# A change to a kernel

A Trainium2 kernel in raw Bass. Each change is traced through the code before it is run; then its result is given, and at the end why.

## The inputs

The reference program's inputs, by name, type and shape:

~~~text
x: float32 [625, 512]
src: int32 [20000]
dst: int32 [20000]
edge_weight: float32 [20000]
node_vec: float32 [625]
L0_gnn_W0_1: float32 [512, 512]
L0_gnn_W1_1: float32 [512, 512]
L0_gnn_b1: float32 [512]
L0_gnn_W0_2: float32 [512, 512]
L0_gnn_W1_2: float32 [512, 512]
L0_gnn_b2: float32 [512]
L0_mix_Wq: float32 [512, 512]
L0_mix_bq: float32 [512]
L0_mix_Wk: float32 [512, 512]
L0_mix_bk: float32 [512]
L0_mix_Wv: float32 [512, 512]
L0_mix_bv: float32 [512]
L0_mix_Wo: float32 [512, 512]
L0_mix_bo: float32 [512]
L0_mix_temperature: float32 [1]
L0_ffn_w_gate: float32 [1408, 512]
L0_ffn_w_up: float32 [1408, 512]
L0_ffn_w_down: float32 [512, 1408]
L1_gnn_W: float32 [1024, 512]
L1_gnn_b: float32 [512]
L1_mix_Wq: float32 [512, 512]
L1_mix_Wkv: float32 [1024, 512]
L1_ffn_Wg: float32 [512, 8]
L1_ffn_W1: float32 [8, 512, 1024]
L1_ffn_b1: float32 [8, 1024]
L1_ffn_W2: float32 [8, 1024, 512]
L1_ffn_b2: float32 [8, 512]
L2_gnn_W1: float32 [512, 1024]
L2_gnn_att_src1: float32 [4, 256]
L2_gnn_att_dst1: float32 [4, 256]
L2_gnn_b1: float32 [1024]
L2_gnn_W2: float32 [1024, 1024]
L2_gnn_att_src2: float32 [4, 256]
L2_gnn_att_dst2: float32 [4, 256]
L2_gnn_b2: float32 [1024]
L2_gnn_fcW: float32 [1024, 512]
L2_gnn_fcb: float32 [512]
L2_mix_Wq: float32 [512, 512]
L2_mix_Wk: float32 [512, 512]
L2_mix_Wv: float32 [512, 512]
L2_mix_Wo: float32 [512, 512]
L2_mix_omega_q: float32 [64, 64]
L2_mix_omega_k: float32 [64, 64]
L2_ffn_Wr: float32 [15, 512]
L2_ffn_br: float32 [15]
L2_ffn_W1: float32 [16, 512, 2048]
L2_ffn_b1: float32 [16, 2048]
L2_ffn_W2: float32 [16, 2048, 512]
L2_ffn_b2: float32 [16, 512]
L3_gnn_weight: float32 [512, 512]
L3_mix_Wq: float32 [512, 512]
L3_mix_bq: float32 [512]
L3_mix_Wk: float32 [512, 512]
L3_mix_bk: float32 [512]
L3_mix_Wv: float32 [512, 512]
L3_mix_bv: float32 [512]
L3_mix_Wo: float32 [512, 512]
L3_mix_bo: float32 [512]
L3_mix_W1: float32 [512, 128]
L3_mix_b1: float32 [128]
L3_mix_W2: float32 [128, 512]
L3_mix_b2: float32 [512]
L3_mix_g1: float32 [512]
L3_mix_be1: float32 [512]
L3_mix_g2: float32 [512]
L3_mix_be2: float32 [512]
L3_ffn_w_up: float32 [128, 512]
L3_ffn_w_down: float32 [512, 128]
~~~

## The kernel

This version passes the check below. Parts that the changes do not touch are left out, as marked.

~~~python
from contextlib import ExitStack
import numpy as np
import concourse.bass as bass
from concourse import mybir
ALU = mybir.AluOpType
ACT = mybir.ActivationFunctionType
AX = mybir.AxisListType
F32 = mybir.dt.float32
F16 = mybir.dt.float16
BF16 = mybir.dt.bfloat16
F32R = mybir.dt.float32r
I32 = mybir.dt.int32
U32 = mybir.dt.uint32
NODES = 625
ROWS = 125
TILES = NODES // ROWS
DIM = 512
CH = DIM // 128
HALVES = [(0, 313), (313, NODES)]
# ... lines 20 to 24 left out
EDGE_TILES = EDGES // ROWS
# ... lines 26 to 34 left out
TOPC = TOP1 // 2
# ... lines 36 to 38 left out
EXP2, FF2 = 16, 2048
# ... lines 40 to 45 left out
        self.sem, self.count = sem, 0
# ... lines 47 to 70 left out
def product(rows, terms, cols=None, at=0):
    return ("sum", rows, at, cols, terms)
def turned(rows, cols, source, ident, at=0):
    return ("turn", rows, at, cols, (source, ident))
def fill(nc, bank, products):
    for kind, rows, at, cols, terms in products:
# ... lines 77 to 87 left out
def chunk(c):
    return slice(c * 128, (c + 1) * 128)
# ... lines 90 to 109 left out
        for sem in held:
# ... lines 111 to 125 left out
    def nth(self, name):
        return self.names.index(name) + 1
class RowNorm:
    def __init__(self, core, sb, signal, ones, src, dst, eps=1e-5):
        self.core, self.src, self.dst, self.eps = core, src, dst, eps
# ... lines 131 to 138 left out
        self.rows_normed = signal("rows_normed")
    def on_vector(self, dve):
        nc, done, y, q = self.core.nc, self.core.vector_done, self.y[:, :], self.q[:, :]
        def step(last):
            last.then_inc(done.sem, 1)
            dve.wait_ge(done.sem, done.up())
# ... lines 145 to 166 left out
    def __init__(self, core, sb, signal, ones, src, dst, groups, eps=1e-5, like=None):
        self.core, self.src, self.dst, self.groups, self.eps, self.ones = core, src, dst, groups, eps, ones
# ... lines 169 to 177 left out
        self.rows_normed = signal("rows_normed")
# ... lines 179 to 183 left out
        def step(last):
            last.then_inc(done.sem, 1)
            dve.wait_ge(done.sem, done.up())
# ... lines 187 to 207 left out
    def __init__(self, core, sb, signal, src, dst, groups, before=None, eps=1e-5):
        self.core, self.src, self.dst, self.groups, self.eps = core, src, dst, groups, eps
# ... lines 210 to 228 left out
        def step(last):
            last.then_inc(done.sem, 1)
            dve.wait_ge(done.sem, done.up())
# ... lines 232 to 239 left out
        step(nc.vector.scalar_tensor_tensor(out=q, in0=y, scalar=-0.5, in1=ve, op0=ALU.mult, op1=ALU.mult))
        step(nc.vector.tensor_tensor(q, q, y, ALU.mult))
        step(nc.vector.scalar_tensor_tensor(out=y, in0=q, scalar=1.5, in1=y, op0=ALU.add, op1=ALU.mult))
# ... lines 243 to 256 left out
def aligned(at):
    return (at + 31) // 32 * 32
# ... lines 259 to 262 left out
def layer0(core, c, d):
# ... lines 264 to 269 left out
    FT = FFN0 // 128
    GROUPS0 = CH * FT
    STAGE = TILES * DIM // 2
    with ExitStack() as ctx:
# ... lines 274 to 282 left out
        b1 = sb("b1", [128, CH])
        temp = sb("temp", [ROWS, 1])
        signal = signals(nc, ctx, "a0_")
        sem = {n: signal(n) for n in [
            "constants_made", "x_landed0", "x_landed1", "src_landed", "dst_landed", "rows_landed", "weight_landed", "node_landed",
            "targets_made", "wq_landed", "wk_landed", "wv_landed", "w11_landed", "w01_landed", "w12_landed", "wo_landed", "w02_landed",
            "moments_taken", "roots_taken", "normed", "iotas_cast", "least_taken", "spread_filled",
            "spans_known", "steps_known", "tables_made", "scalar_filled", "scalar_freed", "summed", "added", "stored",
            "scaled", "biased", "squashed", "flows_known", "exponents_done", "weighed", "scaled_h", "bias_landed", "vector_filled",
# ... lines 292 to 299 left out
        with ExitStack() as early:
# ... lines 301 to 346 left out
            def load_step(engine, steps, n):
# ... lines 348 to 352 left out
                else:
                    shifts.append(engine.value_load(step_i[k:k + 1, 0:1], min_val=-EDGE_TILES * WINDOWS - 1,
                                                    max_val=EDGE_TILES))
# ... lines 356 to 527 left out
                    def step(last):
                        last.then_inc(done.sem, 1)
                        dve.wait_ge(done.sem, done.up())
# ... lines 531 to 675 left out
        H = sb2("H", [128, 3 * CH * NODES])
# ... lines 677 to 683 left out
        hT = H[:, 0:FT * NODES].rearrange("p (f n) -> p f n", f=FT)
# ... lines 685 to 709 left out
        norm = GroupNorm(core, Scope(nc, ctx, "a0n_"), lambda name: signal("f0_" + name), c.ones[0:ROWS, 0:1], c.x, c.xn,
                         [(0, TILES - 1), (TILES - 1, TILES)])
# ... lines 712 to 714 left out
        before = len(for_scalar.names)
        for_scalar, for_vector = Turns([core.bank(j) for j in range(4)]), Turns([core.bank(4 + j) for j in range(4)])
# ... lines 717 to 935 left out
                def step(last):
                    last.then_inc(done.sem, 1)
                    dve.wait_ge(done.sem, done.up())
# ... lines 939 to 944 left out
                def tt(out, a, b, op):
                    step(nc.vector.tensor_tensor(s[out][:, :], s[a][:, :], s[b][:, :], op))
                def ts(out, a, s1, s2, op0, op1):
                    step(nc.vector.tensor_scalar(s[out][:, :], s[a][:, :], s1, s2, op0, op1))
                dve.wait_ge(sem["small_landed"], 48)
# ... lines 950 to 1115 left out
def layer1_attention(core, c, d, ahead):
    nc = core.nc
    EPS = 1e-6
    with ExitStack() as ctx:
# ... lines 1120 to 1137 left out
        sem = {n: signal(n) for n in [
            "scalar_filled", "scalar_freed", "vector_filled", "vector_freed", "cleared", "wk_landed", "wv_landed",
            "wq_landed", "w_landed", "b_landed", "low_made", "exponents_done", "mapped", "kv_made", "divided",
            "weights_saved", "gate_landed", "gat_landed", "att1_landed", "att2_landed", "att_folded"]}
        stage_landed = [signal(f"stage_landed{k}") for k in range(CH)]
        norm = GroupNorm(core, sb, signal, c.ones[0:ROWS, 0:1], c.x, c.xn, [(0, TILES - 1), (TILES - 1, TILES)])
        for_scalar = Turns([core.bank(j) for j in range(4)])
        for_vector = Turns([core.bank(j) for j in c.degrees + [j for j in range(4, BANKS) if j not in c.degrees]])
        pieces = [("k", t, 0, DIM) for t in range(TILES)] + [("q", m, a, e) for m in range(CH) for a, e in HALVES]
        with nc.Block() as block:
# ... lines 1148 to 1152 left out
            def _(pe):
# ... lines 1154 to 1169 left out
                def gather(m):
                    for a, e in HALVES:
                        for_dve(("mean", m, a), [product(128, [(c.xn[:, s, chunk(m)], c.CT[:, s, a:e])
                                                               for s in range(TILES)], e - a)])
# ... lines 1174 to 1259 left out
            def _(dve):
                done = core.vector_done
                def step(last):
                    last.then_inc(done.sem, 1)
                    dve.wait_ge(done.sem, done.up())
# ... lines 1265 to 1269 left out
                def cut_low(n):
                    kind, i, a, e = pieces[n]
                    rows = ROWS if kind == "k" else 128
# ... lines 1273 to 1277 left out
                def put_high(n):
                    kind, i, a, e = pieces[n]
                    rows = ROWS if kind == "k" else 128
# ... lines 1281 to 1401 left out
def layer1_ffn(core, c, d, ahead):
    nc = core.nc
    FT = FF1 // 128
    with ExitStack() as ctx:
# ... lines 1406 to 1408 left out
        b1 = sb("b1", [128, EXP1, FT])
        b2 = sb("b2", [128, EXP1, CH])
        S = sb("S", [ROWS, TILES, EXP1])
# ... lines 1412 to 1415 left out
        place = sb("place", [ROWS, TOP1])
# ... lines 1417 to 1420 left out
        xgT = sb("xgT", [128, CH, TOP1])
        hT = sb("hT", [128, FT, TOP1])
        oT = sb("oT", [128, CH, TOP1])
        rows = sb("rows", [TOPC, 2, 2, DIM])
# ... lines 1425 to 1440 left out
        sem = {n: signal(n) for n in [
            "scalar_filled", "scalar_freed", "vector_filled", "vector_freed", "place_made", "less_max", "exponents_done",
            "shares_known", "ranked", "chosen", "b1_landed", "b2_landed", "w1_landed0", "w1_landed1",
            "w2_landed0", "w2_landed1", "rows_stored", "rows_got0", "rows_got1", "rows_added", "loops_added",
            "xn_stored", "picked", "indexed", "rows_in0", "rows_in1"]}
        norm = GroupNorm(core, sb, signal, c.ones[0:ROWS, 0:1], c.x, c.xn, [(0, 3), (3, TILES)])
# ... lines 1447 to 1450 left out
        for_scalar, for_vector = Turns([core.bank(j) for j in range(4)]), Turns([core.bank(4 + j) for j in range(4)])
        with nc.Block() as block:
            @block.tensor
            def _(pe):
# ... lines 1455 to 1471 left out
                def gather(e):
                    if e < BY_PRODUCT:
                        pe.wait_ge(sem["chosen"], e + 1)
                        for k in range(CH):
                            for_act(("gather", e, k), [product(128, [(c.xn[:, t, chunk(k)], P[:, e % 2, t, :])
                                                                     for t in range(TILES)], TOP1)])
                        return
                    pe.wait_ge(sem[f"rows_in{e % 2}"], 32 * fetches(e))
                    for i in range(2):
                        for_act(("gather", e, i), [turned(128, TOPC, rows_in[:, e % 2, i, chunk(k)],
                                                          c.ident[0:TOPC, 0:TOPC], at=128 * k) for k in range(CH)])
# ... lines 1483 to 1498 left out
                def turn(e):
# ... lines 1500 to 1684 left out
            def _(dve):
                done = core.vector_done
                def step(last):
                    last.then_inc(done.sem, 1)
                    dve.wait_ge(done.sem, done.up())
# ... lines 1690 to 1695 left out
                def order(e):
# ... lines 1697 to 1720 left out
                    weights = nc.vector.scalar_tensor_tensor(out=gate[:, :, e], in0=rank[:, 0, :, e], scalar=float(TOP1),
# ... lines 1722 to 1831 left out
            def _(gp):
# ... lines 1833 to 1862 left out
                for e in range(last_expert - 1):
                    gp.wait_ge(sem["scalar_freed"], for_scalar.nth(("turn", e, 1)))
                    gp.dma_start(c.expert_rows[e * TOP1:(e + 1) * TOP1, :].rearrange("(i r) n -> r i n", r=TOPC),
                                 rows[:, e % 2, :, :]).then_inc(rows_stored[e % 2], 16)
# ... lines 1867 to 1872 left out
def layer2_attention(core, c, d, ahead):
    nc = core.nc
    EPS, CLAMP = 1e-8, 50.0
    NH = GAT_HEADS
    with ExitStack() as ctx:
# ... lines 1878 to 1890 left out
        gather = sb("gather", [128, 2 * NH])
# ... lines 1892 to 1921 left out
        sem = {n: signal(n) for n in [
            "cleared", "scalar_filled", "scalar_freed", "vector_filled", "vector_freed",
# ... lines 1924 to 1930 stand in the diff
        with nc.Block() as block:
# ... lines 1932 to 1952 left out
            def _(pe):
# ... lines 1954 to 1958 left out
                def for_dve(name, products):
                    n = for_vector.add(name)
                    if n in (2, 3):
                        pe.wait_ge(sem["carried_read"], n - 1)
# ... lines 1963 to 2127 left out
                pe.wait_ge(sem["fc_landed"], 16)
# ... lines 2129 to 2144 left out
                pe.wait_ge(sem["routes_landed"], 32)
# ... lines 2146 to 2154 left out
            def _(act):
# ... lines 2156 to 2222 left out
                                         ACT.Copy).then_inc(sem["carried_read"], 1)
# ... lines 2224 to 2282 left out
                exponents(1, 3)
# ... lines 2284 to 2293 stand in the diff
                done = core.vector_done
# ... lines 2295 to 2300 left out
                def step(last):
                    last.then_inc(done.sem, 1)
                    dve.wait_ge(done.sem, done.up())
# ... lines 2304 to 2443 left out
                for t in range(TILES + 2):
                    if t < TILES:
                        combine_tile(1, 3, t)
                    if t >= 2:
                        add_bank(t - 2, "fc")
                        dve.wait_ge(sem["vector_freed"], for_vector.met)
# ... lines 2450 to 2455 stand in the diff
# ... lines 2456 to 2468 left out
                sync.wait_ge(sem["scalar_filled"], for_scalar.nth(("q", CH - 1, HALVES[1][0])))
                get(Wm["v"], w_view(d["L2_mix_Wv"]), "wv_landed")
                sync.wait_ge(sem["scalar_filled"], for_scalar.nth(("k", CH - 1, HALVES[1][0])))
# ... lines 2472 to 2483 left out
                sync.wait_ge(sem["weights_back"], 16 * len(ROW_PARTS))
                for n, at, rows in ((0, TILES, ROWS), (NODES, 3, ROWS), (NODES + 3 * ROWS, 1, 1120 - NODES - 3 * ROWS)):
                    sync.dma_start(c.sorted_y[n:n + at * rows, :].rearrange("(t r) n -> r t n", r=rows),
                                   c.AT[0:rows, 0:at, 0:DIM]).then_inc(sem["rows_filled"], 16)
# ... lines 2488 to 2491 left out
                sync.wait_ge(sem["scalar_filled"], for_scalar.nth(("turn", 1, TILES - 1, 1)))
                ahead.load_wb(sync, 0, 1, d["L2_ffn_W2"][0][:, 1, :])
                sync.wait_ge(sem["rows_filled"], 48)
def layer2_ffn(core, c, d, ahead):
    nc = core.nc
    QT = 4
    SL = 128 // QT
    FT = FF2 // 128
    HC = FF2 // QT // 2
    NC = HC // 128
    LIST = 64
    EMPTY = 4
    COLS = EXP2 + EMPTY
    RUNS = COLS
    PLACED = 35 * SL
    TRASH = 39 * SL
    OTHERS, HEAVY = range(2)
    with ExitStack() as local:
# ... lines 2510 to 2517 left out
        xgT = part_of_spare(128, CH * SL).rearrange("p (c n) -> p c n", c=CH)
        h = part_of_spare(128, 2 * HC).rearrange("p (a n) -> p a n", a=2)
        hT = part_of_spare(128, 2 * NC * 128).rearrange("p (a c n) -> p a c n", a=2, c=NC)
        at_last = part_of_spare(128, NODES)
        part = part_of_spare(128, DIM)
        y = part_of_spare(SL, DIM)
        part_row = hT.rearrange("p a c n -> p (a c n)")[0:1, 0:7 * LIST]
        b1 = part_of_spare(128, EXP2 * FT).rearrange("p (e f) -> p e f", e=EXP2)
        b2 = part_of_spare(EXP2, DIM)
        ohT = c.xn[0:EXP2, :, :].rearrange("p t n -> p (t n)")[:, 0:NODES]
        pos = sb("pos", [ROWS, TILES], I32)
        posf = sb("posf", [ROWS, TILES])
# ... lines 2530 to 2532 left out
        heavy_i = sb("heavy_i", [1, 1], I32)
# ... lines 2534 to 2538 left out
        tab_i = sb("tab_i", [1, 7, LIST], I32)
        oh = sb("oh", [ROWS, TILES, EXP2])
        spot = sb("spot", [1, 2])
        xsT, move = c.xnT, c.CT
# ... lines 2543 to 2545 left out
        load_wa, load_wb = ahead.load_wa, ahead.load_wb
        small_landed = signal("small_landed")
        with ExitStack() as inner:
# ... lines 2549 to 2562 left out
            scal = sb2("scal", [COLS, 9])
            bodies, alone, few, mixed, body_end, runs_at, first_run, slots_c, stores_c = [scal[:, n:n + 1] for n in range(9)]
# ... lines 2565 to 2580 left out
            reach, left, single_place, wide_place, from_last, least, moved, in_mixed, in_few, gap, sooner_slots, next_line = [
                at_last[0:COLS, n * LINE:(n + 1) * LINE] for n in range(12)]
            next_row = next_line[:, 0:COLS]
            marks = sb2("marks", [COLS, 4, LINE])
            packed = part_row.rearrange("p (k n) -> p k n", k=7)
            names = ["numbers_made", "constants_made", "edges_turned", "edges_kept", "chosen", "counted", "counts_kept",
                     "score_spread", "shift_spread", "places_known", "second_chosen", "sizes_made", "columns_made",
                     "columns_spread", "table_made", "ranked", "moves_made", "sorted_filled", "sorted_freed",
                     "tokens_ready", "upper_hidden", "upper_kept", "lower_hidden", "lower_kept", "upper_turned",
                     "lower_turned", "upper_biased", "lower_biased", "upper_gelu", "lower_gelu", "summed",
                     "parts_kept", "groups_added", "y_ready", "y_stored", "y_free", "tail_known", "heavy_chosen",
                     "spread", "rows_spread", "last_marked", "rows_added"]
            sem = {n: signal(n) for n in names}
            norm = GroupNorm(core, sb2, signal, c.ones[0:ROWS, 0:1], c.x, c.xn, [(0, TILES)])
            gathered = [signal(f"gathered{t}") for t in range(TILES)]
            hid, turn = [core.bank(0), core.bank(1)], [core.bank(2), core.bank(3)]
# ... lines 2597 to 2602 stand in the diff
            edge_groups = [[(t, s) for s in range(4)] for t in range(TILES)] + [[(t, 4) for t in range(4)], [(4, 4)]]
            SLOTS_AT, VISITS_AT = 132, 132 + 4 * LIST
            of_slots = small[0:1, SLOTS_AT:VISITS_AT].rearrange("p (k n) -> p k n", k=4)
            of_visits = small[0:1, VISITS_AT:VISITS_AT + 3 * RUNS].rearrange("p (k n) -> p k n", k=3)
# ... lines 2607 to 2611 left out
            def token_at(eng, n):
                v = eng.value_load(tab_i[0:1, 0, bass.ds(n, 1)], min_val=0, max_val=2 ** 15 - 1)
                return within(v >> 4, 0, NODES)
# ... lines 2615 to 2641 left out
            def slots_of(eng):
# ... lines 2643 to 2657 stand in the diff
                        sync.wait_ge(sem["lower_hidden"], end)
                        load_wa(sync, b, 1, wa_of(e, 1))
                        sync.wait_ge(sem["summed"], end)
                        for a in range(2):
                            load_wb(sync, b, a, wb_of(e, a))
                    sync.wait_ge(sem["heavy_chosen"], 1)
# ... lines 2664 to 2671 stand in the diff
                    load(OTHERS, e, end)
                    sync.wait_ge(sem["table_made"], 1)
# ... lines 2674 to 2685 left out
                def _(pe):
# ... lines 2687 to 2711 left out
                    def spread_sizes():
# ... lines 2713 to 2720 left out
                        nc.tensor.matmul(wide[0:COLS, 64:66], sooner, V[:, 0:2], start=True, stop=True)
# ... lines 2722 to 2733 stand in the diff
                        pe.wait_ge(sem["tokens_ready"], s + 1)
                        for a, half in enumerate(["upper", "lower"]):
                            if a:
                                pe.wait_ge(wa_landed[b][1], loaded)
                            for k in range(CH):
                                for g in range(QT):
                                    last = nc.tensor.matmul(
                                        hid[a][g * SL:(g + 1) * SL, 0:HC], xgT[:, k, :], Wa[b][a][:, k, g, :],
                                        start=(k == 0), stop=(k == CH - 1))
                            last.then_inc(sem[half + "_hidden"], 1)
                    def turn_hidden(s):
                        for a, half in enumerate(["upper", "lower"]):
# ... lines 2746 to 2749 left out
                            last.then_inc(sem[half + "_turned"], 1)
# ... lines 2751 to 2762 left out
                    def spread_tables():
                        pe.wait_ge(sem["columns_made"], 1)
                        for k, terms in enumerate([[(col("slot_rows"), index), (token0, inside)],
                                                   [(col("expert"), inside)], [(col("visit"), in1)],
                                                   [(col("slot_rows"), index), (col("stored"), inside)]]):
                            for n, (of, by) in enumerate(terms):
                                nc.tensor.matmul(of_slots[:, k, :], of, by, start=(n == 0), stop=(n == len(terms) - 1))
                        for k, terms in enumerate([[(col("expert"), of_visit1), (col("expert"), of_visit3)],
                                                   [(col("end1"), of_visit1), (col("end3"), of_visit3)],
                                                   [(col("run"), of_visit3)]]):
                            for n, (of, by) in enumerate(terms):
                                last = nc.tensor.matmul(of_visits[:, k, :], of, by, start=(n == 0),
                                                        stop=(n == len(terms) - 1))
                        last.then_inc(sem["columns_spread"], 1)
# ... lines 2777 to 2781 left out
                    nc.tensor.matmul(small[0:ROWS, 464:464 + EXP2], col("shift")[0:EXP2, :].to_broadcast([EXP2, ROWS]),
                                     c.ident[0:EXP2, 0:EXP2], start=True, stop=True).then_inc(sem["spread"], 1)
                    sort(3)
# ... lines 2785 to 2801 stand in the diff
                        nc.tensor.matmul(bank[:, at_col:at_col + ROWS], posf[:, t:t + 1].to_broadcast([ROWS, 128]),
# ... lines 2803 to 2807 left out
                    nc.tensor.matmul(small[:, 256:257], final[:, :].to_broadcast([1, 128]), c.ones[0:1, 0:1], start=True,
# ... lines 2809 to 2816 stand in the diff
                    w2_before(HEAVY, 2, 16)
# ... lines 2818 to 2889 left out
                    pe.wait_ge(small_landed, 32)
# ... lines 2891 to 2893 left out
                    pe.wait_ge(sem["parts_kept"], slots)
# ... lines 2895 to 2907 left out
                    keep_busy(6)
# ... lines 2909 to 2917 stand in the diff
                            act.wait_ge(sem[half + "_hidden"], s + 2)
                            nc.scalar.activation(h[:, a, :], hid[a][:, 0:HC], ACT.Copy).then_inc(sem[half + "_kept"], 1)
# ... lines 2920 to 2922 left out
                    def gelus(s):
                        for a, half in enumerate(["upper", "lower"]):
                            act.wait_ge(sem[half + "_biased"], s + 1)
                            nc.scalar.activation(hT[:, a, :, :], hT[:, a, :, :], ACT.Gelu).then_inc(
# ... lines 2927 to 2934 left out
                    take_sorted(5)
# ... lines 2936 to 2941 stand in the diff
                        nc.scalar.activation(spot[:, 1:2], spot[:, 0:1], ACT.Gelu)
# ... lines 2943 to 2957 left out
                def _(dve):
                    done = core.vector_done
                    def step(last):
                        last.then_inc(done.sem, 1)
                        dve.wait_ge(done.sem, done.up())
                    ts, tt, stt = nc.vector.tensor_scalar, nc.vector.tensor_tensor, nc.vector.scalar_tensor_tensor
# ... lines 2964 to 3007 left out
# ... lines 3008 to 3014 stand in the diff
                    step(stt(out=scores, in0=wide[0:COLS, 72:72 + COLS], scalar=float(EXP2), in1=ids, op0=ALU.mult,
# ... lines 3016 to 3023 left out
                    nc.vector.tensor_copy(heavy_i[:, :], peak[0:1, :]).then_inc(sem["heavy_chosen"], 1)
# ... lines 3025 to 3040 left out
                    ts(real_line, ids_line, float(EXP2), None, ALU.is_lt)
                    ts(empty_line, ids_line, -float(EXP2), 0.0, ALU.add, ALU.max)
# ... lines 3043 to 3048 stand in the diff
# ... lines 3049 to 3099 left out
                    tt(full, used_c, many, ALU.subtract)
# ... lines 3101 to 3106 stand in the diff
                    step(ts(nothing, single_c, odd, 0.0, ALU.add, ALU.is_equal))
                    step(stt(out=empties, in0=nothing, scalar=2.0, in1=odd, op0=ALU.mult, op1=ALU.add))
# ... lines 3109 to 3133 left out
                    step(tt(turn_no, in_few, gap, ALU.add))
# ... lines 3135 to 3149 stand in the diff
                    ts(end_p, taken_all, 2.5, -1.25, ALU.mult, ALU.add)
# ... lines 3151 to 3166 left out
                    ts(of_visit1, ids, own(rank_line), own(marks[:, 2, :]), ALU.is_equal, ALU.mult)
                    ts(of_visit3, ids, visit3, own(listed), ALU.is_equal, ALU.mult)
# ... lines 3169 to 3174 stand in the diff
                    ts(off1, order_of, col("slot0"), None, ALU.subtract)
# ... lines 3176 to 3184 left out
                    tt(index, index1, index3, ALU.add).then_inc(sem["columns_made"], 1)
                    row0 = number[0:1, :]
                    by_16, is_last = early[0:1, :], past[0:1, :]
                    dve.wait_ge(sem["constants_made"], 1)
                    nc.vector.tensor_copy(packed[:, 3, 0:9], scal[0:1, :])
                    dve.wait_ge(sem["columns_spread"], 1)
                    ts(by_16, of_slots[:, 0, :], float(EXP2), None, ALU.mult)
                    nc.vector.tensor_copy(packed[:, 4, :], of_slots[:, 2, :])
                    ts(packed[:, 6, :], of_slots[:, 3, :], float(TRASH), None, ALU.add)
                    nc.vector.tensor_copy(packed[:, 5, 0:RUNS], of_visits[:, 0, :])
                    nc.vector.tensor_copy(packed[:, 1, 0:RUNS], of_visits[:, 1, :])
                    step(nc.vector.tensor_copy(packed[:, 2, 0:RUNS], of_visits[:, 2, :]))
# ... lines 3197 to 3202 stand in the diff
                    step(reduce(late[:, :], marked[:, :, :], AX.X, ALU.add))
                    step(tt(posf[:, :], posf[:, :], late[:, :], ALU.add))
                    ts(is_last, row0, stores_c[0:1, :], None, ALU.is_equal)
                    nc.vector.tensor_copy(pos[:, :], posf[:, :]).then_inc(sem["places_known"], 1)
                    dve.wait_ge(sem["places_known"], 1)
# ... lines 3208 to 3222 stand in the diff
                            sem["groups_added"], 1)
                        dve.wait_ge(sem["groups_added"], s * 2 + 1)
                        nc.vector.tensor_tensor(part[0:SL, :], part[0:SL, :], sums[2 * SL:3 * SL, :], ALU.add).then_inc(
                            sem["groups_added"], 1)
                        dve.wait_ge(sem["groups_added"], s * 2 + 2)
# ... lines 3228 to 3243 stand in the diff
                    step(nc.vector.tensor_tensor(lane[:, :], lane[:, :], final_all[:, :], ALU.add))
                    nc.vector.tensor_scalar(at_last[:, 0:4 * ROWS], order[:, 0:4 * ROWS], lane[:, 0:1], None, ALU.is_equal)
# ... lines 3246 to 3278 left out
                    dve.wait_ge(norm.rows_normed, TILES)
                @block.gpsimd
                def _(gp):
                    nc.gpsimd.iota(eid_i[:, :], [[0, 1]], base=0, channel_multiplier=1)
                    nc.gpsimd.iota(rows_i[:, 0:LIST], [[1, LIST]], base=0, channel_multiplier=0).then_inc(
# ... lines 3284 to 3287 left out
                    nc.gpsimd.memset(at_last[0:COLS, LIST:3 * LIST], 0.0).then_inc(sem["numbers_made"], 1)
# ... lines 3289 to 3291 left out
                    for of, begin, base, pace in ((of_light, 4, 102, 2), (of_light, 7, 103, 2), (of_heavy, 5, 102, 3),
                                                  (of_heavy, 6, 103, 3), (of_heavy, 8, 104, 3)):
                        last = nc.gpsimd.iota(of[:, begin:begin + 56:5], [[pace, 12]], base=base, channel_multiplier=0)
                    last.then_inc(sem["numbers_made"], 1)
                    nc.gpsimd.memset(packed[:, :, :], 0.0)
                    nc.gpsimd.memset(spot[:, :], 0.0)
                    nc.gpsimd.memset(xsT[:, :, NODES:NODES + SL], 0.0).then_inc(sem["constants_made"], 1)
                    for g in range(QT):
                        gp.wait_ge(sem["constants_made"], 1 + g)
                        nc.gpsimd.iota(lane_i[g * SL:(g + 1) * SL, :], [[0, 1]], base=0, channel_multiplier=1).then_inc(
                            sem["constants_made"], 1)
                    gp.wait_ge(sem["table_made"], 1)
                    stores = stores_of(gp)
                    with gp.Fori(0, stores) as s:
                        place = stored_at(gp, s)
                        gp.wait_ge(sem["y_ready"], s + 2)
                        gp.dma_start(c.sorted_y[bass.ds(place, SL), :], y).then_inc(sem["y_stored"], 16)
# ... lines 3309 to 3311 left out
                    for t in TAIL:
                        nc.gpsimd.indirect_dma_start(
                            out=fetched[:, t, :], out_offset=None, in_=c.sorted_y[0:PLACED, :],
                            in_offset=bass.IndirectOffsetOnAxis(ap=pos[:, t:t + 1], axis=0)).then_inc(gathered[t], 16)
def layer3(core, c, d, out):
# ... lines 3317 to 3319 left out
    HW = 2 * HEADS
# ... lines 3321 to 3325 left out
    with ExitStack() as ctx:
# ... lines 3327 to 3332 left out
        b1 = sb("b1", [FF3, 1])
# ... lines 3334 to 3343 left out
        gather = sb("gather", [128, HW])
# ... lines 3345 to 3347 left out
        offset = sb("offset", [128, 1])
# ... lines 3349 to 3355 left out
        hT = sb("hT", [FF3, NODES])
# ... lines 3357 to 3378 left out
        sem = {n: signal(n) for n in [
            "scalar_filled", "scalar_freed", "vector_filled", "vector_freed", "cleared", "wq_landed", "wk_landed",
            "wv_landed", "wo_landed", "wg_landed", "gains_landed", "bv_landed", "late_landed", "ffn_landed", "sized",
            "widened", "inverse_made", "clipped", "exponents_done", "sink_made", "values_scaled",
            "queries_scaled", "kv_made", "rows_rounded", "hidden_rounded", "tile_done", "stored", "gains_folded"]}
# ... lines 3384 to 3387 left out
        for_scalar, for_vector = Turns([core.bank(j) for j in range(4)]), Turns([core.bank(4 + j) for j in range(4)])
        with nc.Block() as block:
# ... lines 3390 to 3597 left out
                def step(last):
                    last.then_inc(core.scales_stepped.sem, 1)
                    gp.wait_ge(core.scales_stepped.sem, core.scales_stepped.up())
# ... lines 3601 to 3722 left out
            def _(dve):
                done = core.vector_done
                def step(last):
                    last.then_inc(done.sem, 1)
                    dve.wait_ge(done.sem, done.up())
# ... lines 3728 to 3755 left out
                        nc.vector.tensor_copy(R[i][:, t, :], take(("rows", i, t))[0:ROWS, :]).then_inc(
                            sem["vector_freed"], 1)
# ... lines 3758 to 3874 left out
                        nc.vector.scalar_tensor_tensor(out=c.x[:, t, :], in0=take(("last", t))[0:ROWS, :], scalar=1.0,
                                                       in1=c.x[:, t, :], op0=ALU.mult, op1=ALU.add,
                                                       accum_out=mean[:, t:t + 1]).then_inc(sem["vector_freed"], 1)
# ... lines 3878 to 3893 left out
                def round_hidden(g):
                    a, b = GROUPS[g]
                    rows, big_, inv_ = h[:, a:b, :], big[:, 1, a:b], inv[:, 1, a:b]
# ... lines 3897 to 3907 left out
                    nc.vector.tensor_scalar(rows, rows, ROUND, ROUND + 127.0, ALU.add, ALU.min).then_inc(
# ... lines 3909 to 3954 left out
STAGES = 7
# ... lines 3956 to 3962 stand in the diff
    ahead.wa_landed = [[signal(f"wa_landed{b}{a}") for a in range(2)] for b in range(2)]
    ahead.wb_landed = [[signal(f"wb_landed{b}{a}") for a in range(2)] for b in range(2)]
# ... lines 3965 to 3969 left out
    def load_wb(sync, b, a, weights):
        sync.dma_start(piece("b", b, a), weights).then_inc(ahead.wb_landed[b][a], 16)
    ahead.piece, ahead.load_wa, ahead.load_wb = piece, load_wa, load_wb
def build(nc, d, out, stages=STAGES, first=1):
    with ExitStack() as ctx:
        core = Core(nc, ctx)
# ... lines 3976 to 3985 stand in the diff
# ... lines 3986 to 4058 left out
~~~

## The check

Each version is built for the chip and then run in the instruction-level simulator with its race detector on. The run must end, and the outputs must be finite and agree with the reference within bounds. A version can fail by a data race, a semaphore race, a deadlock, NaN or inf, wrong values, a read of memory that it has not written, or a refusal by the build. The simulator fills memory that was never written with NaN and refuses most reads of bytes that still belong to an earlier tile.

## Change 1, to the kernel above

~~~diff
--- before.py
+++ after.py
@@ -1924,7 +1924,7 @@
             "scored", "tops_taken", "shifts_made", "low_added", "higher_taken", "exponents_done", "weighted",
             "features_made", "kv_made", "heads_divided", "bias1_landed", "bf_landed", "bias_added", "wq_landed",
             "wk_landed", "omega_landed", "wv_landed", "wo_landed", "w20_landed", "w21_landed", "bias2_landed",
-            "fc_landed", "weights_back", "rows_filled", "routes_landed", "carried_read"]}
+            "fc_landed", "weights_back", "rows_filled", "routes_landed", "carried_read", "high_made"]}
         norm = GroupNorm(core, sb, signal, c.ones[0:ROWS, 0:1], c.x, c.xn, [(0, TILES - 1), (TILES - 1, TILES)])
         free = [j for j in range(4, BANKS) if j not in c.carried]
         for_scalar, for_vector = Turns([core.bank(j) for j in range(4)]), Turns([core.bank(j) for j in free + c.carried])
@@ -2284,10 +2284,17 @@
                 norm.ready_scalar()
                 for t in range(TILES):
                     turned_to(outT[:, CH:2 * CH, :], ("turn", 1, t, 1), t, ACT.Relu)
+                def keep_high(t):
+                    act.wait_ge(norm.rows_normed, t + 1)
+                    nc.scalar.activation(ahead.xn_high[:, t, :], c.xn[:, t, :], ACT.Copy).then_inc(sem["high_made"], 1)
                 norm.on_scalar(act, 0)
+                for t in range(TILES - 1):
+                    keep_high(t)
                 for t in range(TILES):
                     if t == 2:
                         norm.on_scalar(act, 1)
+                    if t == TILES - 1:
+                        keep_high(t)
                     turned_to(c.xnT, ("next", t), t, ACT.Copy)
             @block.vector
             def _(dve):
@@ -2450,6 +2457,10 @@
                         last = norm.take_stats(t - 2)
                         if t >= TILES:
                             norm.on_vector(dve, t - TILES, last)
+                for t in range(TILES):
+                    dve.wait_ge(sem["high_made"], t + 1)
+                    dve.wait_ge(sem["scalar_filled"], for_scalar.nth(("next", t)))
+                    nc.vector.tensor_tensor(c.xn_low[:, t, :], c.xn[:, t, :], ahead.xn_high[:, t, :], ALU.subtract)
                 take("logits")
             @block.sync
             def _(sync):
@@ -2597,6 +2608,7 @@
             sums, wide = core.bank(4), core.bank(5)
             small, order = core.bank(6), core.bank(7)
             sort_banks = [core.bank(b) for b in (0, 1, 2, 3, 4, 5, 0, 1)]
+            sort_halves = [(0, 312, 0), (311, NODES, 1)]
             last_rows = [order, small, wide, hid[0], hid[1]]
             TAIL = (3, 4, 0, 1, 2)
             edge_banks = [turn[0], turn[1], sums]
@@ -2643,15 +2655,15 @@
                 return scalar(eng, 7, 14, LIST - 2)
             def stores_of(eng):
                 return scalar(eng, 8, 13, LIST - 3)
+            def wa_of(e, a):
+                return d["L2_ffn_W1"][bass.ds(e, 1), :, a, :].rearrange("a p n -> (a p) n")
+            def wb_of(e, a):
+                return d["L2_ffn_W2"][bass.ds(e, 1), :, a, :].rearrange("a p n -> (a p) n")
             with nc.Block() as block:
                 @block.sync
                 def _(sync):
                     sync.dma_start(b1[:, :, :], d["L2_ffn_b1"]).then_inc(small_landed, 16)
                     sync.dma_start(b2, d["L2_ffn_b2"]).then_inc(small_landed, 16)
-                    def wa_of(e, a):
-                        return d["L2_ffn_W1"][bass.ds(e, 1), :, a, :].rearrange("a p n -> (a p) n")
-                    def wb_of(e, a):
-                        return d["L2_ffn_W2"][bass.ds(e, 1), :, a, :].rearrange("a p n -> (a p) n")
                     def load(b, e, end):
                         sync.wait_ge(sem["upper_hidden"], end)
                         load_wa(sync, b, 0, wa_of(e, 0))
@@ -2664,8 +2676,7 @@
                     e = sync.value_load(heavy_i[0:1, 0:1], min_val=0, max_val=EXP2 - 1)
                     for a in range(2):
                         load_wa(sync, HEAVY, a, wa_of(e, a))
-                    for a in range(2):
-                        load_wb(sync, HEAVY, a, wb_of(e, a))
+                    load_wb(sync, HEAVY, 0, wb_of(e, 0))
                     sync.wait_ge(sem["second_chosen"], 1)
                     e = sync.value_load(second_i[0:1, 0:1], min_val=0, max_val=EXP2 - 1)
                     end = sync.value_load(second_i[0:1, 1:2], min_val=0, max_val=LIST)
@@ -2722,12 +2733,14 @@
                         nc.tensor.matmul(wide[0:COLS, 66:68], c.ones[0:COLS, 0:COLS], V[:, 3:5], start=True,
                                          stop=True).then_inc(sem["spread"], 1)
                     def sort(n):
-                        k, (lo, hi) = n % CH, HALVES[n // CH]
+                        k, (lo, hi, _) = n % CH, sort_halves[n // CH]
                         for t in range(TILES - 1, -1, -1):
                             if n == 0:
                                 pe.wait_ge(sem["moves_made"], TILES - t)
-                            last = nc.tensor.matmul(sort_banks[n][:, 0:hi - lo], c.xn[:, t, chunk(k)],
-                                                    move[:, t, lo:hi], start=(t == TILES - 1), stop=(t == 0))
+                            for i, rows in enumerate((ahead.xn_high, c.xn_low)):
+                                last = nc.tensor.matmul(sort_banks[n][:, 0:hi - lo], rows[:, t, chunk(k)],
+                                                        c.moves[:, t, lo:hi], start=(t == TILES - 1 and i == 0),
+                                                        stop=(t == 0 and i == 1))
                         last.then_inc(sem["sorted_filled"], 1)
                     def w1(b, s, loaded):
                         pe.wait_ge(wa_landed[b][0], loaded)
@@ -2785,17 +2798,19 @@
                     sort(4)
                     pe.wait_ge(sem["sorted_freed"], 2)
                     w1(OTHERS, 0, 16)
-                    spread_tables()
                     sort(5)
                     pe.wait_ge(sem["sorted_freed"], 4)
                     turn_hidden(0)
                     sort(6)
+                    sort(7)
                     pe.wait_ge(sem["sorted_freed"], 5)
                     w2_before(OTHERS, 1, 16)
-                    sort(7)
+                    spread_tables()
                     pe.wait_ge(sem["table_made"], 1)
                     bodies_c, alone_c, few_c, mixed_c = bodies_of(pe), alone_of(pe), few_of(pe), mixed_of(pe)
                     alone_at, run0, slots = body_end_of(pe), first_run_of(pe), slots_of(pe)
+                    pe.wait_ge(sem["sorted_freed"], 2 * CH)
+                    w1(HEAVY, 1, 16)
                     pe.wait_ge(sem["places_known"], 1)
                     for t in range(TILES):
                         bank, at_col = (order, t * ROWS) if t < 4 else (small, 0)
@@ -2809,8 +2824,6 @@
                                      stop=True).then_inc(sem["spread"], 1)
                     def visit_loaded(s):
                         return visit_of(pe, within(s, 0, LIST - 1)) * 16 + 16
-                    pe.wait_ge(sem["sorted_freed"], 2 * CH)
-                    w1(HEAVY, 1, 16)
                     turn_hidden(1)
                     loaded = visit_of(pe, 2) * 16 + 16
                     w1(OTHERS, 2, loaded)
@@ -2909,9 +2922,9 @@
                 @block.scalar
                 def _(act):
                     def take_sorted(n):
-                        k, (lo, hi) = n % CH, HALVES[n // CH]
+                        k, (lo, hi, skip) = n % CH, sort_halves[n // CH]
                         act.wait_ge(sem["sorted_filled"], n + 1)
-                        nc.scalar.activation(xsT[:, k, lo:hi], sort_banks[n][:, 0:hi - lo], ACT.Copy).then_inc(
+                        nc.scalar.activation(xsT[:, k, lo + skip:hi], sort_banks[n][:, skip:hi - lo], ACT.Copy).then_inc(
                             sem["sorted_freed"], 1)
                     def keep_hidden(s):
                         for a, half in enumerate(["upper", "lower"]):
@@ -2936,6 +2949,9 @@
                     gelus(0)
                     take_sorted(6)
                     take_sorted(7)
+                    act.wait_ge(sem["heavy_chosen"], 1)
+                    e = act.value_load(heavy_i[0:1, 0:1], min_val=0, max_val=EXP2 - 1)
+                    load_wb(act, HEAVY, 1, wb_of(e, 1))
                     act.wait_ge(sem["table_made"], 1)
                     slots = slots_of(act)
                     with act.Fori(1, slots) as s:
@@ -3008,7 +3024,7 @@
                     step(tt(rank, ranks, oh[:, :, :], ALU.mult))
                     step(reduce(posf[:, :], rank, AX.X, ALU.add))
                     def move_rows(t):
-                        ts(move[:, t, :], move[:, 0, :], posf[:, t:t + 1], None, ALU.is_equal).then_inc(
+                        ts(c.moves[:, t, :], move[:, 0, :], posf[:, t:t + 1], None, ALU.is_equal).then_inc(
                             sem["moves_made"], 1)
                     move_rows(TILES - 1)
                     dve.wait_ge(sem["score_spread"], 1)
@@ -3043,6 +3059,19 @@
                     ts(col("rest"), padded, -1.0, None, ALU.add)
                     step(ts(col("expert"), eid, float(EXP2 - 1), None, ALU.min))
                     step(stt(out=empty_number, in0=real_line, scalar=float(LIST), in1=empty_line, op0=ALU.mult, op1=ALU.add))
+                    def gather(s, place):
+                        dve.wait_ge(sem["lower_hidden"], s + 1)
+                        nc.vector.tensor_copy(xgT[:, :, :], xsT[:, :, bass.ds(place, SL)]).then_inc(
+                            sem["tokens_ready"], 1)
+                    def add_bias(s, e):
+                        for a, half_of in enumerate(["upper", "lower"]):
+                            dve.wait_ge(sem[half_of + "_turned"], s + 1)
+                            nc.vector.tensor_tensor(
+                                hT[:, a, :, :].rearrange("p c (g n) -> p (c g) n", g=QT),
+                                turn[a][:, 0:HC].rearrange("p (f n) -> p f n", n=SL),
+                                b1[:, bass.ds(e, 1), a * 8:(a + 1) * 8].rearrange(
+                                    "p a f -> p (a f)").unsqueeze(2).to_broadcast([128, 8, SL]),
+                                ALU.add).then_inc(sem[half_of + "_biased"], 1)
                     def own(line):
                         return line[:, 0:1]
                     def row_of(line):
@@ -3101,6 +3130,8 @@
                     ts(first_run, taken_c, 2.0, None, ALU.max)
                     ts(below, many, -1.0, float(EMPTY), ALU.mult, ALU.add)
                     step(ts(halved, many, 0.5, -0.25, ALU.mult, ALU.add))
+                    dve.wait_ge(sem["sorted_freed"], CH)
+                    gather(0, 0)
                     step(ts(halved, halved, ROUND, None, ALU.add))
                     step(ts(halved, halved, ROUND, -2.0, ALU.subtract, ALU.mult))
                     step(tt(odd, halved, many, ALU.add))
@@ -3135,15 +3166,9 @@
                     stt(out=row_of(sooner_slots), in0=row_of(turn_no), scalar=own(turn_no), in1=row_of(length),
                         op0=ALU.is_lt, op1=ALU.mult)
                     step(reduce(three_no, row_of(length), AX.X, ALU.add))
-                    def gather(s, place):
-                        dve.wait_ge(sem["lower_hidden"], s + 1)
-                        nc.vector.tensor_copy(xgT[:, :, :], xsT[:, :, bass.ds(place, SL)]).then_inc(
-                            sem["tokens_ready"], 1)
                     step(reduce(start, row_of(sooner_slots), AX.X, ALU.add))
                     tt(begin, start, runs_at, ALU.add)
                     tt(slots_c, runs_at, three_no, ALU.add)
-                    dve.wait_ge(sem["sorted_freed"], CH)
-                    gather(0, 0)
                     ts(is_first, own(turn_no), 0.0, None, ALU.is_equal)
                     tt(visit3, first_run, own(turn_no), ALU.add)
                     ts(end1, own(slot0_line), 2.5, -1.25, ALU.mult, ALU.add)
@@ -3169,6 +3194,8 @@
                     step(tt(at_heavy, at_heavy, past, ALU.mult))
                     ts(other_end, behind_begin, -1.0, end_p, ALU.mult, ALU.add)
                     step(tt(heavy_of, heavy_of, at_heavy, ALU.add))
+                    dve.wait_ge(small_landed, 32)
+                    add_bias(0, 0)
                     stt(out=col("end3"), in0=other_end, scalar=is_first, in1=behind_begin, op0=ALU.mult, op1=ALU.add)
                     step(tt(order_of, heavy_of, light_of, ALU.subtract))
                     step(stt(out=order_of, in0=order_of, scalar=heavy, in1=light_of, op0=ALU.mult, op1=ALU.add))
@@ -3197,6 +3224,9 @@
                     step(tt(packed[:, 0, :], by_16, of_slots[:, 1, :], ALU.add))
                     nc.vector.tensor_copy(tab_i[:, :, :], packed[:, :, :]).then_inc(sem["table_made"], 1)
                     dve.wait_ge(sem["table_made"], 1)
+                    slots = slots_of(dve)
+                    dve.wait_ge(sem["sorted_freed"], 2 * CH)
+                    gather(1, token_at(dve, 1))
                     dve.wait_ge(sem["spread"], 2)
                     step(tt(marked[:, :, :], oh[:, :, :],
                             small[0:ROWS, 464:464 + EXP2].unsqueeze(1).to_broadcast([ROWS, TILES, EXP2]), ALU.mult))
@@ -3208,15 +3238,6 @@
                     step(tt(is_last, is_last, packed[:, 6, :], ALU.mult))
                     dve.wait_ge(sem["constants_made"], 1 + QT)
                     reduce(final[:, :], is_last, AX.X, ALU.add).then_inc(sem["tail_known"], 1)
-                    def add_bias(s, e):
-                        for a, half_of in enumerate(["upper", "lower"]):
-                            dve.wait_ge(sem[half_of + "_turned"], s + 1)
-                            nc.vector.tensor_tensor(
-                                hT[:, a, :, :].rearrange("p c (g n) -> p (c g) n", g=QT),
-                                turn[a][:, 0:HC].rearrange("p (f n) -> p f n", n=SL),
-                                b1[:, bass.ds(e, 1), a * 8:(a + 1) * 8].rearrange(
-                                    "p a f -> p (a f)").unsqueeze(2).to_broadcast([128, 8, SL]),
-                                ALU.add).then_inc(sem[half_of + "_biased"], 1)
                     def fold_before(s):
                         dve.wait_ge(sem["parts_kept"], s)
                         nc.vector.tensor_tensor(part[0:SL, :], part[0:SL, :], sums[SL:2 * SL, :], ALU.add).then_inc(
@@ -3228,16 +3249,11 @@
                         dve.wait_ge(sem["y_free"], s)
                         nc.vector.tensor_tensor(y, part[0:SL, :], sums[3 * SL:4 * SL, :], ALU.add).then_inc(
                             sem["y_ready"], 1)
-                    dve.wait_ge(small_landed, 32)
-                    add_bias(0, 0)
-                    slots = slots_of(dve)
                     def slot(s):
                         _, e = slot_at(dve, s)
                         gather(s + 1, token_at(dve, s + 1))
                         add_bias(s, e)
                         fold_before(s)
-                    dve.wait_ge(sem["sorted_freed"], 2 * CH)
-                    gather(1, token_at(dve, 1))
                     dve.wait_ge(sem["spread"], 3)
                     nc.vector.tensor_copy(lane[:, :], lane_i[:, :])
                     step(nc.vector.tensor_copy(final_all[:, :], small[:, 256:257]))
@@ -3956,7 +3972,9 @@
 def hold_expert_weights(nc, ctx, sb, ahead):
     PIECE = 4096
     place = {("a", 0, 0): 4, ("a", 0, 1): 5, ("b", 0, 0): 6, ("b", 0, 1): 7,
-             ("a", 1, 0): 1, ("a", 1, 1): 2, ("b", 1, 0): 3, ("b", 1, 1): 0}
+             ("a", 1, 0): 0, ("a", 1, 1): 2, ("b", 1, 0): 3, ("b", 1, 1): 1}
+    at_high = aligned(nc.sbuf_base) + 4 * PIECE * place["b", 1, 1]
+    ahead.xn_high = nc.alloc_sbuf_tensor_at("xn_high", [ROWS, TILES, DIM], F32R, offset=at_high)
     ahead.arena = sb("arena", [128, 8 * PIECE])
     ahead.br = sb("br", [ROWS, EXP2 - 1])
     signal = signals(nc, ctx, "w2_")
@@ -3976,10 +3994,14 @@
         c = Shared()
         sb = Scope(nc, ctx, "")
         c.x = sb("x_rows", [ROWS, TILES, DIM])
+        at_xn = aligned(nc.sbuf_base)
         c.xn = sb("xn_rows", [ROWS, TILES, DIM])
+        c.xn_low = nc.alloc_sbuf_tensor_at("xn_low", [ROWS, TILES, DIM], F32R, offset=at_xn)
         c.xnT = sb("xn_turned", [128, CH, NODES + 63])
         c.AT = sb("weights_from_to", [ROWS, TILES, NODES])
+        at_CT = aligned(nc.sbuf_base)
         c.CT = sb("edges_from_to", [ROWS, TILES, NODES])
+        c.moves = nc.alloc_sbuf_tensor_at("moves", [ROWS, TILES, NODES], F32R, offset=at_CT)
         c.ident = sb("ident", [128, 128])
         c.ones = sb("ones", [128, 128])
         c.below = sb("below", [128, 128])
~~~

### Trace

1. Hunks in order.
- Attention names: new semaphore `high_made`.
- Attention ACT: `keep_high(t)` copies `c.xn` to `ahead.xn_high` (F32R).
- Attention DVE: `c.xn_low = c.xn - xn_high`.
- FFN: `sort_halves` (0,312,0), (311,625,1).
- `wa_of`/`wb_of` hoisted; sync no longer makes the first load of HEAVY b-piece 1, ACT does, after `take_sorted(7)`.
- `sort` uses two F32R products per tile.
- PE: `sort(7)` goes before the `sorted_freed` 5 wait, `spread_tables()` after `w2_before(OTHERS, 1, 16)`, `w1(HEAVY, 1, 16)` earlier.
- `take_sorted` gets a skip column.
- `move_rows` writes `c.moves`.
- DVE: definitions of `gather` and `add_bias` hoisted; `gather(0, 0)`, `add_bias(0, 0)`, `gather(1, ...)` and `slots_of` all run earlier.
- Arena places 0 and 1 swap; three aliases are added at `at_high`, `at_xn` and `at_CT`.

2. Space and aliases. `xn_high` is 5*512*4 = 10240 bytes, inside one 16384-byte piece, at place 1. `xn_low` sits on `c.xn` and `moves` on `c.CT`, same shapes and strides. The subtraction is element on element in place, so no shifted overlap arises. Whether the left-out attention code keeps anything in arena place 1 until its end is not printed.

3. Who orders `xn_low` against the other readers of `c.xn`? ACT waits `rows_normed >= t+1` before copying; DVE waits `high_made >= t+1` and `scalar_filled` for ("next", t), so the transpose that reads tile t is complete. For t=0 and t=4 alike the two waits cover both readers. ACT's `keep_high(0..3)` needs only group 0 of the norm, whose `on_scalar(act, 0)` is ahead of it; `keep_high(4)` follows `on_scalar(act, 1)`. No cycle shows.

4. Sort widths. n=0: 312 columns, 1248 bytes; n=4: 314 columns, 1256 bytes; both fit a 2048-byte bank. Half 0 writes `xsT` columns 0:312, half 1 writes 312:625 from bank columns 1:314, so all 625 are covered once. The start flag is on (t=4, i=0), the stop on (t=0, i=1): one group per bank.

5. `load_wb(act, HEAVY, 1, ...)` overwrites place 1, which holds `xn_high`. ACT issues it after `take_sorted(7)`, which waits `sorted_filled >= 8`. Matmuls complete in program order, so all reads of `xn_high` are over. The piece's semaphore still receives 16. This one is ordered.

6. Banks on PE. `sort(6)` and `sort(7)` write banks 0 and 1, which held hidden slot 0. Is `sort(7)` too early? ACT's copy is `hid[a]` with `then_inc(sem[half + "_kept"], 1)`; the waits inside `turn_hidden` (left out) would have to cover both halves before turning `h`. The old `sort(6)` relied on the same function for bank 0. `w2_before` writes bank 4 after `sorted_freed` 5. `w1(HEAVY, 1, 16)` follows `sorted_freed` 8, so both banks are read out.

7. Can `gather(0, 0)` deadlock at its earlier place? It needs `sorted_freed` 4, hence `sort(3)`, which PE issues after the product of `col("shift")`. The lines that make `shift` and PE's wait before that product are left out, so this cannot be settled from print.

8. `add_bias(0, 0)` now precedes `columns_made`. It needs `upper_turned`/`lower_turned` 1, from `turn_hidden(0)`. On PE that now comes before `spread_tables()`, which waits `columns_made`. PE's `w2_before(OTHERS, 1, 16)` needs the gelus of slot 0, which need only `_biased` 1, already incremented. So the chain runs without a cycle.

9. Which bytes does `add_bias(0, 0)` write, and who else uses them? It writes `hT[:, a, :, :]` for a=0,1. HC = 2048/4/2 = 256, NC = 2, so `hT` is 2*2*128 = 512 floats per partition. The file has `part_row = hT.rearrange("p a c n -> p (a c n)")[0:1, 0:7 * LIST]` and `packed = part_row.rearrange("p k n -> ...")` with k=7: `packed` is floats 0..447 of partition 0 of `hT`. In the old order the whole `packed` stage ended before `add_bias(0, 0)`. Now the stage follows it.

10. Does the moved `spread_tables()` protect the alias? PE issues `w2_before` (which consumes slot 0's `hT`), then the table products with `last.then_inc(sem["columns_spread"], 1)`. Matmuls complete in issue order, so once DVE passes `dve.wait_ge(sem["columns_spread"], 1)`, ACT's gelu and PE's reads of `hT` are finished. The copies to `packed[:, 4, :]`, `packed[:, 6, :]` and the rest are covered.

11. One write stands before that wait:
`dve.wait_ge(sem["constants_made"], 1)`
`nc.vector.tensor_copy(packed[:, 3, 0:9], scal[0:1, :])`
`dve.wait_ge(sem["columns_spread"], 1)`.
`packed[:, 3, 0:9]` is flat 192..200, that is a=0, c=1, n=64..72 of partition 0 of `hT`. ACT's `gelus(0)` waits `upper_biased >= 1`, given by `add_bias(0, 0)`, then reads and writes `hT[:, 0, :, :]`; afterwards PE reads it in the second product. DVE's copy waits only for `constants_made` 1, a gpsimd signal.

12. Could a left-out DVE wait between `add_bias(0, 0)` and the copy order them? Those lines are unchanged. Before the change they ran ahead of `add_bias(0, 0)`, so a wait there on slot 0's gelu or second product would have blocked the increment it needed. Such a wait cannot exist in the passing code, and the printed steps wait only on `vector_done`. The copy is therefore unordered against ACT's gelu and PE's read of the same bytes.

13. A second effect: gpsimd's `memset(packed[:, :, :], 0.0)` is signalled by `constants_made`, and DVE's printed wait for it comes after `add_bias(0, 0)`. Another path through left-out waits might order the pair. Cells of `packed` beyond the copied ones would hold gelu values instead of zeros; row 3 past 9 and visit cells past 20 seem unread.

14. Gathering early is otherwise sound: `gather(1, token_at(dve, 1))` follows `table_made` and `sorted_freed` 8.

15. Weighing. The unordered write of `packed[:, 3, 0:9]` over `hT` while ACT and PE use slot 0 is present on every schedule as a missing order; it could also spoil token values, but a race detector meets the missing order first. The unseen position of `shift` is only a possibility. The forecast is a data race.

Verdict before the run: it fails with a data race (chance of passing: 5 in 100).

### Result

The version failed with a data race.

~~~text
RaceCondition: Single-core race (core 0)
WRITE(ahead_6_W1) without proper synchronization with prior op READ(ahead_6_W1) which is PE instruction #3891, but this WRITE is only synchronized with PE instructions through #3864.
Prior Instruction I-11496 :  PE Matmult out=[dt.float32@psum_set+264192:[[4096, 32], [1, 512]]] in=[dt.float32@ahead_6_arena_set+27648:[[32768, 128], [1, 512]], dt.float32@ahead_6_W1_set+832:[[4096, 128], [1, 32]]] start_tensor_calc=False stop_tensor_calc=False tile_size=(128, 32) tile_position=(0, 64) 
Current Instruction I-13264 : DVE TensorCopy wait:S[e2_constants_made]>=1 out=[dt.float32@ahead_6_W1_set+832:[[4096, 1], [1, 9]]] in=[dt.float32@r2_11_scal_set:[[9, 1], [1, 9]]] 
~~~

## Trying a fix

Step 11 found this fault: the current DVE TensorCopy at `+832` is `packed[:, 3, 0:9]`, and prior PE #3891 reads columns 832 to 863 of the same `hT`. It must follow `columns_spread`; step 13's lost zeros are restored there too.

~~~diff
--- before.py
+++ after.py
@@ -3214,6 +3214,7 @@
                     by_16, is_last = early[0:1, :], past[0:1, :]
                     dve.wait_ge(sem["constants_made"], 1)
+                    dve.wait_ge(sem["columns_spread"], 1)
+                    step(nc.vector.memset(packed[:, :, :], 0.0))
                     nc.vector.tensor_copy(packed[:, 3, 0:9], scal[0:1, :])
-                    dve.wait_ge(sem["columns_spread"], 1)
                     ts(by_16, of_slots[:, 0, :], float(EXP2), None, ALU.mult)
                     nc.vector.tensor_copy(packed[:, 4, :], of_slots[:, 2, :])
~~~

`columns_spread` is signalled after PE's second product for slot 0, so the copy follows both the gelu and PE's reads. The memset clears stale hidden values, and its `step` orders it before the table copies. No space is added, and `core.vector_done` counts the extra increment. A hidden second fault, such as the gpsimd memset against the early `add_bias(0, 0)`, remains possible, though this run reported none there. Chance of passing: 85 in 100.

The patched version passed the check.

The run bears out that the copy had to follow PE's reads of slot 0's `hT`, which the wait for `columns_spread` ensures: this cures the fault (no chip run). That `w2_before(OTHERS, 1, 16)` makes those reads rests on its left-out body; the message agrees, since its matmul reads `hT` together with arena place 6, the first `b` piece of `OTHERS`. In the cause, "columns 832 to 863 of the same `hT`" is wrong; these are offsets in `ahead_6_W1`, and `hT` starts at 640. The added memset was not tested alone; gpsimd's memset of `packed` now looks redundant, but its removal was not run.

## Why change 1 failed

The deciding rule is in the Trainium skill's overview: engines order themselves only through semaphores, and unsynchronised access to the same memory is a real hazard. Before the change the `packed` stage ended before `add_bias(0, 0)` first filled `hT`, so the copy had no reader to wait for. A chip could feed nine table scalars to the product, or Gelu could overwrite them before they reach the table (not run).

The trace in hindsight. The forecast was right, by the true cause. Steps 9 and 11 decided it, and step 12 rightly argued that unseen waits could not order the pair. Step 9 misquotes the pattern that makes `packed`, which is `"p (k n) -> p k n"`; its offsets are right.

Step 7 stayed open on left-out lines. The patched version keeps `gather(0, 0)` in its early place and passes, so no deadlock arises in the simulator. Steps 2 and 6 also rested on unseen code, and the pass met no fault there. On step 13, the patched version keeps gpsimd's memset of `packed` and the early `add_bias(0, 0)`, and the detector reports nothing, so left-out waits likely order them. Its "seem unread" stays untested, because the patch restores the zeros.

To carry over. When a change moves a buffer's first write ahead of a stage that borrows the same bytes under another name, recompute the offsets and check each write of that stage against a wait covering the buffer's earlier reads and writes on other engines, above all the writes placed before the stage's main wait.
